# A change to a kernel

A Trainium2 kernel in Tile for eight cores. Each change is traced through the code before it is run; then its result is given, and at the end why.

## The inputs

From the reference program:

~~~python
kernel_name = 'mk_prb_d2_jaxref_r8_3f05f6'
~~~

The reference program's inputs, by name, type and shape, before any split over the cores:

~~~text
L0_attn_x: bfloat16 [2, 512, 256]
L0_attn_Wq: bfloat16 [128, 256]
L0_attn_Wk: bfloat16 [128, 256]
L0_attn_Wv: bfloat16 [256, 256]
L0_attn_Wo: bfloat16 [256, 256]
L0_ffn_gate_w: bfloat16 [64, 256]
L0_ffn_w1: bfloat16 [64, 176, 256]
L0_ffn_w2: bfloat16 [64, 256, 176]
L0_ffn_w3: bfloat16 [64, 176, 256]
L0_ffn_sw1: bfloat16 [352, 256]
L0_ffn_sw2: bfloat16 [256, 352]
L0_ffn_sw3: bfloat16 [352, 256]
L1_attn_time_maa_k: bfloat16 [1, 1, 256]
L1_attn_time_maa_v: bfloat16 [1, 1, 256]
L1_attn_time_maa_r: bfloat16 [1, 1, 256]
L1_attn_time_maa_g: bfloat16 [1, 1, 256]
L1_attn_time_decay: bfloat16 [32, 1]
L1_attn_time_faaaa: bfloat16 [32, 1]
L1_attn_Wr: bfloat16 [256, 256]
L1_attn_Wk: bfloat16 [256, 256]
L1_attn_Wv: bfloat16 [256, 256]
L1_attn_Wg: bfloat16 [256, 256]
L1_attn_Wo: bfloat16 [256, 256]
L1_attn_gamma: bfloat16 [256]
L1_attn_beta: bfloat16 [256]
L1_ffn_w_fc: bfloat16 [640, 256]
L1_ffn_w_proj: bfloat16 [256, 640]
~~~

## The kernel

This version passes the check below. Parts that the changes do not touch are left out, as marked.

~~~python
import numpy as np
import ml_dtypes
import concourse.bass as bass
from concourse import mybir
from concourse.kernels.custom_comms import mesh
ALL = ("core_a", "core_b", "hbm")
BF = mybir.dt.bfloat16
F32 = mybir.dt.float32
F16 = mybir.dt.float16
I32 = mybir.dt.int32
U16 = mybir.dt.uint16
OP = mybir.AluOpType
AF = mybir.ActivationFunctionType
AX = mybir.AxisListType
GRP = [list(range(8))]
def input_shard_spec():
    return {
        "L0_attn_x": ("core_a", ("core_b", "hbm"), None),
        "L0_attn_Wq": (ALL, None),
        "L0_attn_Wk": (ALL, None),
        "L0_attn_Wv": (ALL, None),
        "L0_attn_Wo": (None, ALL),
        "L0_ffn_w1": (ALL, None, None),
        "L0_ffn_w2": (ALL, None, None),
        "L0_ffn_w3": (ALL, None, None),
    }
def _cols(parts):
    table, at, o = [], {}, 0
    for name, a in parts:
        table.append(a)
        at[name] = (o, o + a.shape[1])
        o += a.shape[1]
    return np.concatenate(table, axis=1), at
NW = 376
def _consts():
    p = np.arange(128)
    z = lambda n: np.zeros((128, n), np.float32)
    arr = z(NW)
# ... lines 39 to 48 left out
    for e in range(64):
        arr[64 + e, 288 + e] = 1
    for h in range(16):
        arr[h, 360 + h] = 1
    own = z(NW)
    for e in range(8):
        own[e, 352 + e] = 1
    sel = z(16)
    for r in range(64):
        sel[r, (r % 32) // 4 * 2 + r // 32] = 1
    rows64 = (p < 64)[:, None]
    b1, at1 = _cols([("ident", np.eye(128)), ("arr", arr), ("own", own[:, 352:360])])
    b2, at2 = _cols([
        ("tri", (p[:, None] <= p[None, :]) * 1.0),
        ("ones", np.ones((128, 128))),
        ("BD", (p[:, None] // 8 == p[None, :] // 8) * 1.0),
        ("CE", np.eye(128) - (p[:, None] // 8 == p[None, :] // 8) * 0.125),
        ("sel", sel),
        ("hm4", (p[:, None] % 4 == np.arange(4)) * 1.0),
        ("hd", (p[:, None] // 32 == np.arange(4)) * 1.0),
        ("m64x", np.repeat((p[:, None] % 32 == np.arange(32)) * rows64 * 1.0, 32, axis=1)),
    ])
    f16, at16 = _cols([
        ("b16", np.tile(np.repeat(np.arange(16.0), 8), (128, 1))),
        ("a8", np.tile(np.repeat(np.arange(8.0) - 64, 8), (128, 1))),
        ("tokp1", np.repeat(p[:, None] + 258.0 * np.arange(8)[None] + 1, 64, axis=1)),
        ("ee", np.tile((p[:, None] % 8 == np.arange(8)) * 1.0, (1, 8))),
        ("rep", (p[:, None] // 8 == p[None, :] % 16) * 1.0),
        ("bb", (p[:, None] // 8 == np.arange(16)) * 1.0),
        ("se", (p[:, None] % 8 == np.arange(8)) * 1.0),
    ])
    j = p % 64
    i = np.arange(64)
    f, fat = _cols([
        ("iota_p", p[:, None] * 1.0),
        ("niota_p", -p[:, None] * 1.0),
        ("iota4", np.tile(np.arange(4.0), (128, 1))),
        ("D", np.maximum(i[None] - j[:, None] - 1, 0) * 1.0),
        ("NEG", (i[None] <= j[:, None]) * 30000.0),
        ("I64", (i[None] == j[:, None]) * 1.0),
        ("iota128", np.tile(np.arange(128.0), (128, 1))),
        ("m63", -(63.0 - j[:, None])),
        ("m127", -(127.0 - p[:, None])),
        ("rmask", ((p[:, None] // 8) % 4 == np.arange(4)) * 1.0),
    ])
    core = np.zeros((8, 17), np.float32)
    for c in range(8):
        for r in range(8):
            if r // 4 == c // 4 and r < c:
                core[c, r] = 128.0 * (c - 1 - r)
                core[c, 8 + r] = 1.0
        core[c, 16] = 1.0 if c % 4 else 0.0
    bt = ml_dtypes.bfloat16
    return (b1.astype(bt), at1, b2.astype(bt), at2, f16.astype(np.float16), at16, f.astype(np.float32), fat, core)
def bc(ap, axis, n):
    a = ap.unsqueeze(axis)
    s = list(a.shape)
    s[axis] = n
    return a.to_broadcast(s)
def kernel(tc, ins, outs):
    nc = tc.nc
    out = outs[0]
    V, S, P, T = nc.vector, nc.scalar, nc.gpsimd, nc.tensor
    pid = nc.sync.partition_id()
    pid_p = nc.gpsimd.partition_id()
# ... lines 114 to 119 left out
    x_f = ins["L0_attn_x"].rearrange("b s d -> (b s) d")
    def mm(o, l, r, start=True, stop=True):
        return T.matmul(o, l, r, start=start, stop=stop, skip_group_check=True)
    with tc.tile_pool(name="sb", bufs=1) as sb, tc.tile_pool(name="ps", bufs=4, space=bass.MemoryType.PSUM) as ps, \
            tc.tile_pool(name="wk", bufs=2) as wk:
        def st(shape, dt=BF, name=None):
            return sb.tile(shape, dt, name=name)
        NB = {"acc": 2, "bcc": 2, "e": 2, "h": 2}
        def pst(shape, dt=F32, tag="h", name=None):
            return ps.tile(shape, dt, tag=tag, name=name or "ps_" + tag, bufs=NB[tag])
        xo = st([128, 258], name="xo")
# ... lines 131 to 133 left out
        w128 = st([128, 256], name="w128")
# ... lines 135 to 138 left out
        g8 = st([8, 256], name="g8")
        nc.sync.dma_start(out=g8[:], in_=ins["L0_ffn_gate_w"][bass.ds(pid * 8, 8), :])
        cb2 = st(list(b2_np.shape), name="cb2")
        nc.sync.dma_start(out=cb2[:], in_=b2_d[:])
        ch = st(list(h_np.shape), F16, name="ch")
        nc.sync.dma_start(out=ch[:], in_=h_d[:])
        cf = st(list(f_np.shape), F32, name="cf")
        def C(name):
            if name in at1:
                a, b = at1[name]
                return cb1[:, a:b]
            a, b = at2[name]
            return cb2[:, a:b]
        def Ch(name):
            a, b = ath[name]
            return ch[:, a:b]
        def Cf(name):
            a, b = fat[name]
            return cf[:, a:b]
        tdb = st([128, 32], name="tdb")
        ub = st([128, 32], name="ub")
        tdc = st([128, 2], name="tdc")
        wo32 = st([128, 2, 32], name="wo32")
        core = st([128, 17], F32, name="core")
        maa = st([128, 4, 2], name="maa")
        gam = st([128, 256], name="gam")
        bet = st([128, 256], name="bet")
        w1T = st([128, 2, 1408], name="w1T")
        w3T = st([128, 2, 1408], name="w3T")
        w2TB = st([128, 1, 2048], name="w2TB")
        w2TA = st([128, 1, 2048], name="w2TA")
# ... lines 170 to 183 left out
        nc.sync.dma_start_transpose(out=sw3T[:], in_=ins["L0_ffn_sw3"][:])
        for k, c0 in enumerate((0, 128, 224)):
            nc.sync.dma_start_transpose(out=sw2T[:, k:k + 1], in_=ins["L0_ffn_sw2"][:, c0:c0 + 128])
        WT = {}
# ... lines 188 to 191 left out
        nc.sync.dma_start(out=wvn[:], in_=ins["L1_attn_Wv"].rearrange("(t p) d -> p t d", p=128))
        nc.sync.dma_start(out=core[:], in_=core_d[bass.ds(pid, 1), :].to_broadcast([128, 17]))
        nc.sync.dma_start(out=gam[:], in_=ins["L1_attn_gamma"][:].unsqueeze(0).to_broadcast([128, 256]))
        nc.sync.dma_start(out=bet[:], in_=ins["L1_attn_beta"][:].unsqueeze(0).to_broadcast([128, 256]))
        zero = st([128, 1], F32, name="zero")
        eps0 = st([128, 1], F32, name="eps0")
        V.memset(zero[:], 0.0)
        half = st([128, 1], F32, name="half")
        P.memset(half[:], 0.5)
        V.memset(eps0[:], 1e-5)
        eps1 = st([128, 1], F32, name="eps1")
        V.memset(eps1[:], 1e-5 * 144)
        wz = st([128, 512], name="wz")
        V.memset(wz[:], 0.0)
        dume = st([128, 1], F32, name="dume")
        S.activation(out=dume[:], in_=zero[:], func=AF.Sqrt)
        XA = st([128, 8 + 8 * 258], name="XA")
        V.memset(XA[:, 0:8], 0.0)
        XB = XA[:, 8:].rearrange("p (r f) -> p r f", f=258)
        vb = st([128, 2, 16, 2, 8], name="vb")
        VL = st([128, 8, 2, 3, 4], name="VL")
        oT = [st([128, 513], name="oT%d" % b) for b in range(2)]
        idx = st([128, 64], U16, name="idx")
        W2R = st([128, 4, 512], name="W2R")
        DX = st([128, 32, 32], name="DX")
        Q = st([128, 512], name="Q")
        Ap = st([128, 4, 32], name="Ap")
        Ac = st([128, 4, 32], name="Ac")
        ident = C("ident")
        pe_order = tc.manual_schedule(engines={mybir.EngineType.PE, mybir.EngineType.DVE, mybir.EngineType.Activation})
        pe_order.__enter__()
        LG = [pst([128, 4, 88], tag="bcc", name="LG") for _ in range(2)]
        PK = pst([64, 512], tag="acc", name="PK")
        PQ = pst([64, 512], tag="acc", name="PQ")
        def warm(n, o):
            for _ in range(n):
                mm(o, wz[:, 0:o.shape[0]], wz[:, 0:o.shape[-1]])
        warm(11, PQ[:])
        bst = st([128, 6], F32, name="bst")
        mv = st([128, 2], F32, name="mv")
        rstd = st([128, 1], F32, name="rstd")
        xn0 = st([128, 256], name="xn0")
        xs = st([128, 258], name="xs")
        def logits(t):
            for dt in range(2):
                mm(LG[t // 4][:, t % 4], XB[:, t, 128 * dt:128 * dt + 128], wT[:, dt, 288:376],
                   t % 4 == 0 and dt == 0, t % 4 == 3 and dt == 1)
        V.bn_stats(out=bst[:], in_=xo[:, 0:256])
        V.bn_aggr(out=mv[:], in_=bst[:])
        S.activation(out=rstd[:], in_=mv[:, 1:2], func=AF.Sqrt, bias=eps0[:])
        pv = pst([128, 2], tag="e", name="pv")
        for dt in range(2):
            mm(pv[:, dt:dt + 1], xo[:, dt * 128:(dt + 1) * 128], ident[:, 127:128], dt == 0, dt == 1)
        S.copy(xs[:, 256:258], pv[:])
        V.reciprocal(rstd[:], rstd[:])
        V.tensor_scalar(out=xn0[:], in0=xo[:, 0:256], scalar1=mv[:, 0:1], scalar2=rstd[:, 0:1], op0=OP.subtract, op1=OP.mult)
        pt = pst([128, 2, 128], BF, tag="e", name="pt")
        for dt in range(2):
            T.transpose(pt[:, dt], xn0[:, dt * 128:(dt + 1) * 128], ident)
        V.tensor_copy(out=xs[:, 0:256], in_=pt[:].rearrange("p a b -> p (a b)"))
        with tc.collective(replica_groups=GRP, shared_outs=[XB], sems=1) as cc:
            (recv,) = cc.sems
            inc = cc.remote_dma_broadcast_einops(XB, xs[:], remote_sem=recv, repeat="R p f -> S p R f")
            sent0 = cc.last_trigger
            cc.wait_inc(recv, inc, acquire=[XB])
        sent0 = getattr(sent0, "ins", sent0)
        with tc.issue_after(sent0):
            iota_s = st([128, 512], I32, name="iota_s")
            P.iota(iota_s[:], pattern=[[1, 512]], base=0, channel_multiplier=0)
            tokrow = st([128, 1025], F16, name="tokrow")
            P.iota(tokrow[:, 1:1025].rearrange("p (t k) -> p t k", t=8), pattern=[[258, 8], [1, 128]], base=1, channel_multiplier=0, allow_small_or_imprecise_dtypes=True)
            P.memset(tokrow[:, 0:1], -1.0)
            P.dma_start(out=tdb[:], in_=ins["L1_attn_time_decay"][:].rearrange("h o -> o h").to_broadcast([128, 32]))
            P.dma_start(out=ub[:], in_=ins["L1_attn_time_faaaa"][:].rearrange("h o -> o h").to_broadcast([128, 32]))
            for ct in range(2):
                P.dma_start(out=tdc[:, ct:ct + 1], in_=ins["L1_attn_time_decay"][16 * ct:16 * ct + 16, :].to_broadcast([16, 8]))
            P.dma_start(out=wo32[:], in_=ins["L0_attn_Wo"].rearrange("(t p) i -> p t i", p=128))
            for k, n in enumerate("rkvg"):
                P.dma_start(out=maa[:, k], in_=ins["L1_attn_time_maa_" + n].rearrange("a b (t p) -> p (a b t)", p=128))
            P.memset(vb[:], 0.0)
            P.memset(W2R[:], 0.0)
            P.memset(DX[64:128], 0.0)
            P.memset(Q[64:128], 0.0)
            P.memset(Ap[64:128], 0.0)
            P.memset(Ac[64:128], 0.0)
            WoT = st([128, 256], name="WoT")
            P.memset(WoT[:], 0.0)
            for b in range(2):
                P.memset(oT[b][:], 0.0)
        wT = st([128, 2, NW], name="wT")
        small = []
        for dt in range(2):
            pw = pst([128, NW], name="pw")
            mm(pw[:], w128[:, dt * 128:(dt + 1) * 128], C("arr"), True, False)
            mm(pw[:, 352:360], g8[:, dt * 128:(dt + 1) * 128], C("own")[0:8], False, True)
            small.append((wT[:, dt], pw[:]))
        S.copy(*small[0])
        S.copy(*small[1])
        S.activation(out=dume[:], in_=zero[:], func=AF.Exp)
        warm(14, PQ[:])
        logits(0)
        logits(1)
        logits(2)
        logits(3)
        logits(4)
        logits(5)
        logits(6)
        logits(7)
        def proj(o, c0):
            n = 0
            for b in range(2):
                for dt in range(2):
                    mm(o[:].rearrange("p (a t) -> p a t", a=4), wT[:, dt, c0 + 64 * b:c0 + 64 * b + 64], XB[:, 4 * b:4 * b + 4, 128 * dt:128 * dt + 128], n == 0, n == 3)
                    n += 1
        proj(PK, 0)
        m8 = st([128, 8, 8], F32, name="m8")
        nm = st([128, 8], F32, name="nm")
        mask = st([128, 8, 8], BF, name="mask")
        exo = st([128, 8, 8], F32, name="exo")
        exj = st([128, 64], F32, name="exj")
        ssum = st([128, 8], F32, name="ssum")
        gate = st([128, 8, 8], F16, name="gate")
        qm = st([128, 8, 16], U16, name="qm")
        for hf in range(2):
            h4 = slice(4 * hf, 4 * hf + 4)
            for t in range(4):
                V.max(out=m8[:, 4 * hf + t], in_=LG[hf][:, t, 0:64])
            V.tensor_tensor(out=mask[:, h4], in0=LG[hf][:, :, 64:72], in1=m8[:, h4, 5:6].to_broadcast([128, 4, 8]), op=OP.is_ge)
        V.tensor_scalar_mul(nm[:], m8[:, :, 0], -1.0)
        for hf in range(2):
            h4 = slice(4 * hf, 4 * hf + 4)
            V.tensor_tensor(out=exo[:, h4], in0=LG[hf][:, :, 64:72], in1=m8[:, h4, 0:1].to_broadcast([128, 4, 8]), op=OP.subtract)
            V.tensor_scalar(out=qm[:, h4], in0=LG[hf][:, :, 72:88], scalar1=0.0, scalar2=None, op0=OP.is_gt)
            for t in range(4 * hf, 4 * hf + 4):
                last_ex = S.activation(out=exj[:], in_=LG[hf][:, t % 4, 0:64], func=AF.Exp, bias=nm[:, t:t + 1], accum_out=ssum[:, t:t + 1])
        S.activation(out=exo[:], in_=exo[:], func=AF.Exp)
        mkf = mask[:].rearrange("p t e -> p (t e)")
        CN = pst([128, 64], name="CN")
        mm(CN[:], C("tri"), mkf, True, False)
        for t in range(7):
            mm(CN[:, (t + 1) * 8:].rearrange("p (a e) -> p a e", e=8), C("ones"), bc(mask[:, t], 1, 7 - t), False, t == 6)
        proj(PQ, 128)
        vp = pst([128, 2, 32, 4], tag="e", name="vp")
        for t in range(8):
            for dt in range(2):
                mm(vp[:, t // 4, :, t % 4], XB[:, t, 128 * dt:128 * dt + 128], wT[:, dt, 256:288], t == 0 and dt == 0, t == 7 and dt == 1)
        posi = st([128, 64], I32, name="posi")
        ab = st([128, 2, 64], I32, name="ab")
        abh = st([128, 2, 8, 8], F16, name="abh")
        V.scalar_tensor_tensor(out=posi[:], in0=CN[:], scalar=-1025.0, in1=mkf, op0=OP.add, op1=OP.mult)
        V.tensor_scalar(out=ab[:, 0], in0=posi[:], scalar1=4, scalar2=None, op0=OP.arith_shift_right)
        V.tensor_scalar(out=ab[:, 1], in0=posi[:], scalar1=15, scalar2=None, op0=OP.bitwise_and)
        V.tensor_copy(out=abh[:].rearrange("p v t e -> p v (t e)"), in_=ab[:])
        A01 = st([128, 8, 64], F16, name="A01")
        Av = st([128, 2, 8, 64], F16, name="Av")
        B01 = st([128, 8, 128], F16, name="B01")
        V.tensor_tensor(out=A01[:].rearrange("p t (a e) -> p t a e", a=8), in0=bc(abh[:, 0], 2, 8),
                        in1=bc(Ch("a8").rearrange("p (a e) -> p a e", a=8), 1, 8), op=OP.is_equal)
        V.tensor_tensor(out=Av[:, 0], in0=A01[:], in1=Ch("tokp1").rearrange("p (t c) -> p t c", t=8), op=OP.mult)
        V.tensor_tensor(out=B01[:].rearrange("p t (b e) -> p t b e", b=16), in0=bc(abh[:, 1], 2, 16),
                        in1=bc(Ch("b16").rearrange("p (b e) -> p b e", b=16), 1, 8), op=OP.is_equal)
        WM = pst([128, 512], tag="bcc", name="WM")
        warm(1, WM[:])
        LV = pst([128, 64], name="LV")
        for t in range(8):
            mm(LV[:], B01[:, t], Av[:, 0, t], t == 0, t == 7)
        LM = st([128, 2, 64], F16, name="LM")
        kp = st([64, 512], F32, name="kp")
        V.scalar_tensor_tensor(out=kp[:].bitcast(I32), in0=PK[:].bitcast(I32), scalar=-512, in1=iota_s[0:64], op0=OP.bitwise_and, op1=OP.bitwise_or)
        V.tensor_tensor(out=LM[:, 0], in0=LV[:], in1=Ch("ee"), op=OP.mult)
        IW = pst([128, 64], name="IW")
        mm(IW[:], Ch("rep"), LM[:, 0])
        RH = st([128, 8, 16], name="RH")
        V.tensor_tensor(out=RH[:], in0=B01[:].rearrange("p t (b e) -> p t b e", e=8)[:, :, :, 7], in1=bc(A01[:, :, 63], 2, 16), op=OP.mult)
        V.tensor_copy(out=idx[:].rearrange("p (e a) -> p a e", a=8), in_=IW[:].rearrange("p (a e) -> p a e", a=8))
        S.activation(out=Q[0:64], in_=PQ[:], func=AF.Relu)
        vS = st([128, 2, 4, 32], name="vS")
        S.copy(vS[:].rearrange("p b g k -> p (b g k)"), vp[:].rearrange("p b k c -> p (b k c)"))
        XE = st([128, 2, 1024], name="XE")
        for dt in range(2):
            last_gather = P.indirect_copy(XE[:, dt, 0:1008], XA[:, 7 + 128 * dt:1942 + 128 * dt], idx[:, 0:63], True)
        xn = st([128, 8, 256], name="xn")
        for t0 in range(0, 8, 2):
            ptx = pst([128, 2, 256], BF, tag="acc", name="ptx")
            for t in range(2):
                for dt in range(2):
                    T.transpose(ptx[:, t, 128 * dt:128 * dt + 128], XB[:, t0 + t, 128 * dt:128 * dt + 128], ident)
            S.copy(xn[:, t0:t0 + 2], ptx[:])
        RM = pst([128, 2, 16], name="RM")
        for t in range(8):
            for dt in range(2):
                mm(RM[:, dt], xn[:, t, dt * 128:(dt + 1) * 128], RH[:, t], t == 0 and dt == 0, t == 7 and dt == 1)
        S.copy(XE[:, :, 1008:1024], RM[:])
        warm(8, WM[:])
        tk = st([64, 32], F32, name="tk")
        def extremes(r):
            V.max(out=tk[:, 8 * r:8 * r + 8], in_=kp[:])
            if r < 3:
                V.match_replace(out=kp[:], in_to_replace=tk[:, 8 * r:8 * r + 8], in_values=kp[:], imm_value=-3.0e38)
        extremes(0)
        V.reciprocal(ssum[:], ssum[:])
        P.tensor_mul(gate[:], exo[:], bc(ssum[:], 2, 8))
        P.tensor_tensor(out=Av[:, 1].rearrange("p t (a e) -> p t a e", a=8), in0=A01[:].rearrange("p t (a e) -> p t a e", a=8),
                        in1=bc(gate[:], 2, 8), op=OP.mult)
        for r, e0 in ((slice(64, 128), 1), (slice(0, 48), 0)):
            S.copy(W2R[r, :, 256 * e0:256 * e0 + 256], (w2TB if e0 else w2TA)[r, 0].rearrange("p (a e d) -> p e a d", e=2, d=256)[:, e0])
        extremes(1)
        extremes(2)
        ye = st([128, 8, 256], name="ye")
        G = st([128, 8, 1025], name="G")
        YS = st([128, 8, 258], name="YS")
# ... lines 403 to 419 left out
        def act_tanh(pr):
            th = wk.tile([128, 3, 128], F32, tag="th", name="th")
            S.activation(out=th[:], in_=live[pr][0][:], func=AF.Tanh, scale=0.5)
            live[pr].append(th)
            if pr < 3:
                b = wk.tile([128, 3, 128], BF, tag="b", name="b")
                S.copy(b[:], live[pr][1][:])
                live[pr][1] = b
        def act_dve(pr):
            pa, pb_, th = live[pr]
            V.scalar_tensor_tensor(out=th[:], in0=th[:], scalar=1.0, in1=pa[:], op0=OP.add, op1=OP.mult)
            h = wk.tile([128, 3, 128], BF, tag="h", name="h")
            (P if pr < 3 else V).tensor_tensor(out=h[:], in0=th[:], in1=pb_[:], op=OP.mult)
            live[pr] = h
        def act(pr):
            act_tanh(pr)
            act_dve(pr)
        def onehot(e):
            V.tensor_scalar(out=G[:, e], in0=tokrow[:], scalar1=vs[:, 0, e:e + 1], scalar2=None, op0=OP.is_equal)
        ys_ = {}
        def down(pr, now=True):
            h = live[pr]
            e0, e1 = 2 * pr, 2 * pr + 1
            y_ps = pst([128, 2, 256], name="y_ps")
            mm(y_ps[:].rearrange("p a b -> p (a b)"), h[:, 2], W2R[:, pr], True, False)
            mm(y_ps[:, 0], h[:, 0], w2TB[:, 0, e0 * 256:(e0 + 1) * 256], False, False)
            mm(y_ps[:, 1], h[0:112, 1], w2TA[0:112, 0, e1 * 256:(e1 + 1) * 256], False, True)
            ys_[pr] = y_ps
            if now:
                scaled(pr)
        def scaled(pr):
            for e in (2 * pr, 2 * pr + 1):
                S.activation(out=ye[:, e], in_=ys_[pr][:, e % 2], func=AF.Copy, scale=vs[:, 1, e:e + 1])
        def scatter(e, q):
            for t in (2 * q, 2 * q + 1):
                mm(Y[q][:, t % 2], G[:, e, 1 + 128 * t:129 + 128 * t], ye[:, e], t % 2 == 0 and e == 0, False)
        warm(3, WM[:])
        up(0)
        act_tanh(0)
        with tc.issue_after(last_ex.ins):
            gamh = st([128, 256], F32, name="gamh")
            beth = st([128, 256], F32, name="beth")
            maf = st([128, 4, 2], F32, name="maf")
            P.tensor_copy(out=maf[:], in_=maa[:])
            prev = (pid_p + 7) % 8
            P.tensor_copy(out=xo[:, 256:258], in_=XB[:, bass.ds(prev, 1), 256:258].rearrange("p o d -> p (o d)"))
            XO = st([128, 2, 129], name="XO")
            P.tensor_copy(out=XO[:, :, 1:129], in_=XB[:, bass.ds(pid_p, 1), 0:256].rearrange("p o (d t) -> p (o d) t", d=2))
            P.tensor_copy(out=XO[:, :, 0:1], in_=XB[:, bass.ds(prev, 1), 127:256:128].rearrange("p o d -> p d o"))
            Eb = st([128, 32], F32, name="Eb")
            S.activation(out=Eb[:], in_=tdb[:], func=AF.Exp)
            P.tensor_scalar_min(Eb[:], Eb[:], 200.0)
            Ec = st([128, 2], F32, name="Ec")
            S.activation(out=Ec[:], in_=tdc[:], func=AF.Exp)
            P.tensor_scalar(out=Ec[:], in0=Ec[:], scalar1=200.0, scalar2=-1.0, op0=OP.min, op1=OP.mult)
            am = st([128, 2], F32, name="am")
# ... lines 476 to 480 left out
        O = st([128, 16, 128], name="O")
        cq = st([128, 16, 4], name="cq")
        cm = st([128, 16, 4, 4], name="cm")
        T1 = st([128, 16, 2, 16], F32, name="T1")
        VLv = VL[:].rearrange("p g k j h -> p (g k) j h")
        P.tensor_copy(out=VLv[:, :, 0], in_=bc(C("hd"), 1, 16))
        pgs = {}
        def arg_exp(b, hf, i):
            pe_ = pst([128, 2, 256], tag="acc", name="pe_")
            for j in range(2):
                g0 = 16 * b + 8 * i + 4 * j
                mm(pe_[:, j], DX[:, g0:g0 + 4].rearrange("p a b -> p (a b)"), Q[:, 256 * hf:256 * hf + 256])
            pg = wk.tile([128, 2, 256], BF, tag="pg", name="pg", bufs=8)
            pgs[b, hf, i] = pg
            return S.activation(out=pg[:], in_=pe_[:], func=AF.Exp)
        def spread(i):
            pb = pst([128, 4, 128], tag="acc" if i else "bcc", name="pb")
            for k in range(4):
                mm(pb[:, k], sel[:, 4 * i + k:4 * i + k + 1].to_broadcast([128, 128]), Ap[:].rearrange("p a b -> p (a b)"))
            Oi = O[:, 4 * i:4 * i + 4]
            if i == 1:
                Oa = wk.tile([128, 512], BF, tag="Oa", name="Oa", bufs=1)
                S.activation(out=Oa[:], in_=pb[:].rearrange("p a b -> p (a b)"), func=AF.Abs, bias=Cf("niota_p"))
                S.activation(out=Oi.rearrange("p a b -> p (a b)"), in_=Oa[:], func=AF.Relu, scale=-1.0, bias=1.0)
            else:
                V.tensor_scalar(out=Oi, in0=pb[:], scalar1=Cf("iota_p"), scalar2=None, op0=OP.is_equal)
        def values(b):
            g8_ = slice(8 * b, 8 * b + 8)
            VG = pst([128, 8, 2, 16], name="VG")
            for gk in range(8):
                mm(VG[:, gk], O[:, 8 * b + gk], vS[:, b, gk // 2])
            V.tensor_tensor(out=T1[:, g8_], in0=VG[:], in1=bc(cm[:, g8_].rearrange("p k h c -> p k (h c)"), 2, 2), op=OP.mult)
            with nc.allow_low_precision(reason="exact one-hot selection"):
                V.reduce_sum(out=VLv[:, g8_, 1:3], in_=T1[:, g8_].rearrange("p k d (h c) -> p k d h c", c=4), axis=AX.X)
        pend = []
        def finish(b, hf, ATT):
            AT = ATT[:].rearrange("p b (g k j h) -> p (b g) k j h", g=4, k=2, j=3)
            t2 = slice(4 * b + 2 * hf, 4 * b + 2 * hf + 2)
            nd = wk.tile([128, 8, 3, 4], F32, tag="nd", name="nd")
            S.copy(nd[:], AT[:, :, 1])
            V.copy_predicated(out=nd[:], mask=bc(qm[:, t2].rearrange("p t (g h) -> p (t g) h", g=4), 2, 3), data=AT[:, :, 0])
            rec = wk.tile([128, 8, 4], F32, tag="rec", name="rec")
            V.reciprocal(rec[:], nd[:, :, 0])
            o = wk.tile([128, 8, 4, 2], BF, tag="o", name="o")
            V.tensor_tensor(out=o[:].rearrange("p x h d -> p x d h"), in0=nd[:, :, 1:3], in1=bc(rec[:], 2, 2), op=OP.mult)
            def close():
                po = pst([32, 2, 128], BF, tag="e", name="po")
                for k in range(2):
                    T.transpose(po[:, k], o[:, 4 * k:4 * k + 4].rearrange("p x h d -> p (x h d)"), ident)
                S.copy(oT[b][0:32, 1 + 256 * hf:257 + 256 * hf].rearrange("p (k t) -> p k t", k=2), po[:])
            pend.append(close)
        def contract(b, hf):
            ATT = pst([128, 2, 96], name="ATT")
            for gg in range(4):
                for k in range(2):
                    mm(ATT[:, k, 24 * gg:24 * gg + 24], pgs[b, hf, gg // 2][:, gg % 2, 128 * k:128 * k + 128],
                       VL[:, 4 * b + gg].rearrange("p k j h -> p (k j h)"))
            finish(b, hf, ATT)
# ... lines 539 to 553 left out
        V.tensor_scalar(out=kf[:].bitcast(I32), in0=ti_, scalar1=-512, scalar2=None, op0=OP.bitwise_and)
        V.tensor_scalar(out=pi[:], in0=ti_, scalar1=127, scalar2=None, op0=OP.bitwise_and)
        V.tensor_scalar(out=de[:], in0=kf[:], scalar1=kf[:, 0:1], scalar2=None, op0=OP.subtract)
        V.tensor_scalar(out=ci[:], in0=ti_, scalar1=511, scalar2=7, op0=OP.bitwise_and, op1=OP.logical_shift_right)
        dx = V.tensor_tensor(out=DX[0:64], in0=bc(de[:], 1, 32), in1=C("m64x")[0:64].rearrange("p (a b) -> p a b", a=32), op=OP.mult)
        V.tensor_tensor(out=LM[:, 1], in0=LV1[:], in1=Ch("ee"), op=OP.mult)
        LD = st([128, 2, 8], F16, name="LD")
# ... lines 561 to 569 left out
        V.tensor_tensor(out=Ap[0:64], in0=bc(pi[:], 1, 4), in1=bc(hm, 2, 32), op=OP.mult)
        V.tensor_tensor(out=Ac[0:64], in0=bc(ci[:], 1, 4), in1=bc(hm, 2, 32), op=OP.mult)
        down(0, False)
        arg_exp(0, 1, 0)
        VS = pst([128, 2, 8], name="VS")
# ... lines 575 to 577 left out
        V.tensor_copy(out=vs[:, 0], in_=VS[:, 0])
# ... lines 579 to 582 left out
        CI = pst([128, 16], name="CI")
        mm(CI[:], Ac[:].rearrange("p a b -> p (a b)"), sel)
        V.tensor_tensor(out=cq[:], in0=bc(CI[:], 2, 4), in1=bc(Cf("iota4"), 1, 16), op=OP.is_equal)
        cm_i = P.tensor_tensor(out=cm[:], in0=bc(cq[:], 2, 4), in1=bc(bc(C("hd"), 1, 16), 3, 4), op=OP.mult)
        with tc.issue_after(cm_i.ins):
# ... lines 588 to 595 left out
            TM = st([128, 4, 4, 64], name="TM")
            UI = st([128, 16, 64], name="UI")
# ... lines 598 to 609 left out
        Y = [pst([128, 2, 256], tag="bcc", name="Y") for _ in range(2)]
# ... lines 611 to 635 left out
        V.tensor_copy(out=WoT[0:32].rearrange("p (t i) -> p t i", t=2), in_=pwo[:])
# ... lines 637 to 644 left out
        S.activation(out=TMf, in_=arg[:], func=AF.Exp, scale=-1.0)
        junk = st([128, 1280], name="junk")
        S.activation(out=junk[:], in_=wfcT[:].rearrange("p a b -> p (a b)"), func=AF.Abs, accum_out=am[:, 0:1])
# ... lines 648 to 651 left out
        def bulk(q, e0, e1):
            for e in range(e0, e1):
                scatter(e, q)
        def project(q):
            for t in (2 * q, 2 * q + 1):
                mm(Y[q][:, t % 2], oT[t // 4][:, 1 + 128 * (t % 4):129 + 128 * (t % 4)], WoT[:], False, True)
            return (V.tensor_copy if q in (1, 2) else S.copy)(YS[:, 2 * q:2 * q + 2, 0:256], Y[q][:])
# ... lines 659 to 667 left out
        def mixed(n):
            for dt in range(2):
                P.tensor_scalar(out=Wm[n][:, dt], in0=WT[n][:, dt], scalar1=maf[:, "rkvg".index(n), dt:dt + 1], scalar2=None, op0=OP.mult)
            return P.tensor_tensor(out=W1[n][:], in0=WT[n][:], in1=Wm[n][:], op=OP.subtract)
# ... lines 672 to 676 left out
        S.activation(out=junk[:], in_=wpjT[:].rearrange("p a b -> p (a b)"), func=AF.Abs, accum_out=am[:, 1:2])
        PKd = st([128, 32], F32, name="PKd")
        PKl = st([128, 32], F32, name="PKl")
        S.activation(out=PKl[:], in_=Eb[:], func=AF.Exp, scale=Cf("m127"))
        S.activation(out=PKd[:], in_=Eb[:], func=AF.Exp, scale=Cf("m63"))
# ... lines 682 to 687 left out
        for ct in range(2):
# ... lines 689 to 692 left out
        YB = pst([128, 2, 8], tag="e", name="YB")
# ... lines 694 to 699 left out
        V.tensor_copy(out=YS[:, :, 256:258].rearrange("p s t -> p t s"), in_=YB[:])
        bulk(3, 7, 8)
        project(3)
        YR = st([128, 8, 258], name="YR")
        with tc.issue_after(last_pool.ins):
            P.memset(YR[:, :, 256:257], 0.0)
            with tc.collective(replica_groups=GRP, shared_outs=[YR[:]], sems=1) as cc:
                (recv,) = cc.sems
                inc = cc.remote_dma_broadcast_einops(YR[:], YS[:], remote_sem=recv, rearrange="R p S f -> S p R f")
                sent = cc.last_trigger
                cc.wait_inc(recv, inc, acquire=[YR[:]])
        inv = st([128, 128], F32, name="inv")
        P.memset(inv[:], 1.0 / 256)
# ... lines 713 to 722 left out
        S.activation(out=sth[:], in_=ha[:], func=AF.Tanh, scale=0.5)
# ... lines 724 to 729 left out
        V.tensor_scalar(out=m1[:], in0=maf[:, 2], scalar1=-1.0, scalar2=1.0, op0=OP.mult, op1=OP.add)
        WV = pst([128, 2, 256], name="WV")
# ... lines 732 to 739 left out
        V.tensor_scalar(out=amt[:], in0=AMp[:], scalar1=1.0 / 163840, scalar2=1e-5, op0=OP.mult, op1=OP.max)
# ... lines 741 to 743 left out
        def ternary(k, w, join):
            hi = st([128, 1280], name="hi%d" % k)
            lo = st([128, 1280], name="lo%d" % k)
            wf = w[:].rearrange("p a b -> p (a b)")
            V.tensor_scalar(out=hi[:], in0=wf, scalar1=thr[:, 0, k:k + 1], scalar2=None, op0=OP.is_gt)
            def low():
                V.tensor_scalar(out=lo[:], in0=wf, scalar1=thr[:, 1, k:k + 1], scalar2=-1.0, op0=OP.is_lt, op1=OP.mult)
            def both():
                low()
                V.tensor_tensor(out=hi[:], in0=hi[:], in1=lo[:], op=OP.add)
            wq.append((hi, lo))
            return both if join else low
        join0 = ternary(0, wfcT, True)
        V.scalar_tensor_tensor(out=sth[:], in0=sth[:], scalar=1.0, in1=ha[:], op0=OP.add, op1=OP.mult)
        V.scalar_tensor_tensor(out=hs[:], in0=sth[:], scalar=0.5, in1=hb[:], op0=OP.mult, op1=OP.mult)
# ... lines 759 to 764 left out
        S.activation(out=dume[:], in_=eps0[:], func=AF.Sqrt)
# ... lines 766 to 785 left out
        V.bn_stats(out=bs1[:], in_=X1[:, 0:256])
        V.bn_aggr(out=mv1[:], in_=bs1[:])
        S.copy(xe4[:, 0:2], X1[:, 256:258])
        S.activation(out=xe4[:, 2:4], in_=X1[:, 256:258], func=AF.Square)
        S.activation(out=rs1[:, 0:1], in_=mv1[:, 1:2], func=AF.Sqrt, bias=eps0[:])
        MB = pst([128, 2], tag="e", name="MB")
# ... lines 792 to 803 left out
        V.scalar_tensor_tensor(out=vv[:, 1:2], in0=mb[:, 0:1], scalar=mb[:, 0:1], in1=mb[:, 1:2], op0=OP.mult, op1=OP.subtract)
        S.activation(out=rs1[:, 1:2], in_=vv[:, 1:2], func=AF.Sqrt, scale=-1.0, bias=eps0[:])
        V.tensor_copy(out=xT[:, 1, 1:129], in_=pt1[1][:])
        V.tensor_scalar(out=xc[:], in0=xe4[:, 0:2], scalar1=mb[:, 0:1], scalar2=core[:, 16:17], op0=OP.subtract, op1=OP.mult)
        S.activation(out=dume[:], in_=eps0[:], func=AF.Tanh)
        warm(2, W2[:])
        V.reciprocal(rs1[:, 1:2], rs1[:, 1:2])
        V.tensor_scalar(out=xT[:, :, 0:1], in0=xc[:].unsqueeze(2), scalar1=rs1[:, 1:2], scalar2=None, op0=OP.mult)
        def tok(o, n):
            for a, (w, c) in enumerate(((W1[n], 1), (Wm[n], 0))):
                for dt in range(2):
                    mm(o, xT[:, dt, c:c + 128], w[:, dt], a == 0 and dt == 0, a == 1 and dt == 1)
        KP = pst([128, 256], tag="bcc", name="KP")
        VP = pst([128, 256], tag="acc", name="VP")
# ... lines 818 to 829 left out
        V.tensor_tensor(out=hv(kd[:]), in0=hv(KP[:]), in1=bc(PKl[:], 2, 8), op=OP.mult)
        RK = pst([128, 2, 2, 128], tag="bcc", name="RK")
        def chan(rk, n):
            for ct in range(2):
                for a, (w, c) in enumerate(((W1[n], 1), (Wm[n], 0))):
                    for dt in range(2):
                        mm(RK[:, rk, ct], w[:, dt, 128 * ct:128 * ct + 128], xT[:, dt, c:c + 128],
                           rk == 1 and ct == 0 and a == 0 and dt == 0, rk == 0 and ct == 1 and a == 1 and dt == 1)
        chan(1, "k")
        SL = pst([128, 2, 128], name="SL")
        for ct in range(2):
            mm(SL[:, ct], kd[:, ct * 128:(ct + 1) * 128], vsb[:, ct * 128:(ct + 1) * 128])
        V.tensor_tensor(out=hv(kd0[:]), in0=hv(KP[0:64]), in1=bc(PKd[0:64], 2, 8), op=OP.mult)
        chan(0, "r")
        SM = st([128, 2, 128], F32, name="SM")
        V.tensor_tensor(out=SM[:], in0=SL[:], in1=bc(C("BD"), 1, 2), op=OP.mult)
        Ls = st([128, 2, 8], F32, name="Ls")
        V.reduce_sum(out=Ls[:], in_=SM[:].rearrange("p a (h d) -> p a d h", d=8), axis=AX.X)
        SR = st([128, 8, 16], F32, name="SR")
        mesh.tile_mesh_einops_device(tc, SR[:], Ls[:].rearrange("p t d -> p (t d)"), repeat="R p f -> S p R f", replica_groups=GRP)
        SL0 = pst([128, 2, 128], name="SL0")
        for ct in range(2):
# ... lines 852 to 865 left out
        P.tensor_tensor(out=rw[:], in0=rT[:], in1=P1[:], op=OP.mult)
        P.tensor_tensor(out=rw0[:], in0=rT[:, :, 64:128], in1=P1[:, :, 0:64], op=OP.mult)
        V.tensor_tensor(out=S0[:], in0=SL0[:], in1=bc(C("BD"), 1, 2), op=OP.mult)
# ... lines 869 to 872 left out
        GP = pst([128, 256], tag="acc", name="GP")
# ... lines 874 to 877 left out
        S.activation(out=gt[:], in_=GP[:], func=AF.Tanh, scale=0.5)
# ... lines 879 to 881 left out
        P.tensor_tensor(out=gt[:], in0=gt[:], in1=gp[:], op=OP.mult)
        P.tensor_tensor(out=gb[:], in0=gt[:], in1=beth[:], op=OP.mult)
        P.tensor_tensor(out=gg_[:], in0=gt[:], in1=gamh[:], op=OP.mult)
        att = st([128, 4, 4, 2, 64], name="att")
        def intra(q):
            pa = pst([128, 2, 2, 2, 64], tag="e", name="pa")
            for ct in range(2):
                for c in range(2):
                    for hh in range(2):
                        mm(pa[64 * hh:64 * hh + 64, ct, :, c, :], kT[32 * q:32 * q + 32, ct, 64 * c:64 * c + 64],
                           rm[32 * q:32 * q + 32, ct, hh::2, 64 * c:64 * c + 64], ct == 0 and c == 0, ct == 1 and c == 1)
            if q == 1:
                pc = wk.tile([128, 2, 2, 2, 64], BF, tag="pc", name="pc", bufs=1)
                S.copy(pc[:], pa[:])
                pa = pc
            V.tensor_tensor(out=att[:, q], in0=pa[:].rearrange("p a b c i -> p (a b) c i"), in1=bc(TM[:, q], 2, 2), op=OP.mult)
        YI = pst([128, 256], tag="bcc", name="YI")
        OUT = pst([128, 256], tag="acc", name="OUT")
        open_ = [True]
        def idle(n):
            for _ in range(n):
                mm(OUT[:], wz[:, 0:128], wz[:, 0:256], open_[0], False)
                open_[0] = False
        def mix_out(q):
            for k in range(4):
                hp = (k // 2) * 8 + q * 2 + k % 2
                for c in range(2):
                    mm(YI[64 * c:64 * c + 64, 16 * hp:16 * hp + 16], att[:, q, k, c], vbf[:, c, 16 * hp:16 * hp + 16], q == 0 and k == 0, q == 3)
        h2 = st([128, 5, 128], name="h2")
        hr = st([128, 5, 128], F32, name="hr")
        def ffn(k0, k1):
            hp = pst([128, k1 - k0, 128], name="hp")
            for k in range(k0, k1):
                for dt in range(2):
                    mm(hp[:, k - k0], wfq[:, dt, 128 * k:128 * k + 128], xT[:, dt, 1:129], k == k0 and dt == 0, k == k1 - 1 and dt == 1)
            S.activation(out=hr[:, k0:k1], in_=hp[:], func=AF.Relu)
            S.activation(out=h2[:, k0:k1], in_=hr[:, k0:k1], func=AF.Square, scale=s2[:, 0:1])
        intra(0)
        intra(1)
        S.activation(out=dume[:], in_=eps0[:], func=AF.Sqrt)
        ffn(0, 4)
        SC = st([128, 2, 8, 8], F32, name="SC")
        SI = st([128, 2, 8], F32, name="SI")
        for ct in range(2):
            V.tensor_tensor(out=SC[:, ct], in0=SR[:, :, 8 * ct:8 * ct + 8].rearrange("p r d -> p d r"), in1=bc(coef[:, ct], 1, 8), op=OP.mult)
        intra(2)
        V.reduce_sum(out=SI[:], in_=SC[:], axis=AX.X)
        SB = st([128, 2, 16, 8], name="SB")
        V.tensor_tensor(out=SB[:], in0=bc(SI[:], 2, 16), in1=bc(C("BD").rearrange("p (h d) -> p h d", d=8), 1, 2), op=OP.mult)
# ... lines 931 to 934 left out
        for ct in range(2):
# ... lines 936 to 938 left out
        for ct in range(2):
# ... lines 940 to 948 left out
        S.activation(out=sq[:], in_=YI[:], func=AF.Square, scale=0.125 ** 0.5)
        ffn(4, 5)
        pgb = pst([128, 2, 128], BF, name="pgb")
        for ct in range(2):
            T.transpose(pgb[:, ct], gb[:, ct * 128:(ct + 1) * 128], ident)
        gbT = st([128, 2, 128], name="gbT")
        V.reduce_sum(out=gv[:], in_=sq[:].rearrange("p (h d) -> p h d", d=8), axis=AX.X)
        S.activation(out=gr[:], in_=gv[:], func=AF.Sqrt, bias=eps1[:])
# ... lines 957 to 961 left out
        for ct in range(2):
# ... lines 963 to 966 left out
        for ct in range(2):
# ... lines 968 to 972 left out
        for ct in range(2):
# ... lines 974 to 977 left out
        EV = st([128, 8, 256], name="EV")
        o_r = out.rearrange("b s d -> (b s) d").rearrange("(t p) d -> p t d", p=128)
        parts = [slice(32 * k, 32 * k + 32) for k in range(4)]
        with tc.collective(replica_groups=GRP, shared_outs=[EV[h] for h in parts], sems=4) as cc:
            incs = [cc.remote_dma_broadcast_einops(EV[h], fin[h], remote_sem=sm, repeat="R p f -> S p R f")
                    for h, sm in zip(parts, cc.sems)]
            for h, sm, inc in zip(parts, cc.sems, incs):
                cc.wait_inc(sm, inc, acquire=[EV[h]])
        for k, h in enumerate(parts):
            (nc.scalar if k % 2 else nc.sync).dma_start(out=o_r[h], in_=EV[h])
~~~

## The check

Each version is built for the chip and then run in the instruction-level simulator with its race detector on. The run must end, and the outputs must be finite and agree with the reference within bounds. A version can fail by a data race, a semaphore race, a deadlock, NaN or inf, wrong values, a read of memory that it has not written, or a refusal by the build. The simulator fills memory that was never written with NaN and refuses most reads of bytes that still belong to an earlier tile. Tile gives a tile its slot at its first write; tiles of one tag take their slots in the order in which the code first writes them, while other ready work may be reordered; a deadlock over slots is found when the kernel is built.

## Change 1, to the kernel above

~~~diff
--- before.py
+++ after.py
@@ -71,7 +71,7 @@
     f16, at16 = _cols([
         ("b16", np.tile(np.repeat(np.arange(16.0), 8), (128, 1))),
         ("a8", np.tile(np.repeat(np.arange(8.0) - 64, 8), (128, 1))),
-        ("tokp1", np.repeat(p[:, None] + 258.0 * np.arange(8)[None] + 1, 64, axis=1)),
+        ("tokp1", np.repeat(p[:, None] + 128.0 * np.arange(8)[None] + 1, 64, axis=1)),
         ("ee", np.tile((p[:, None] % 8 == np.arange(8)) * 1.0, (1, 8))),
         ("rep", (p[:, None] // 8 == p[None, :] % 16) * 1.0),
         ("bb", (p[:, None] // 8 == np.arange(16)) * 1.0),
@@ -163,6 +163,99 @@
         maa = st([128, 4, 2], name="maa")
         gam = st([128, 256], name="gam")
         bet = st([128, 256], name="bet")
+        zero = st([128, 1], F32, name="zero")
+        eps0 = st([128, 1], F32, name="eps0")
+        V.memset(zero[:], 0.0)
+        half = st([128, 1], F32, name="half")
+        P.memset(half[:], 0.5)
+        V.memset(eps0[:], 1e-5)
+        eps1 = st([128, 1], F32, name="eps1")
+        V.memset(eps1[:], 1e-5 * 144)
+        wz = st([128, 512], name="wz")
+        V.memset(wz[:], 0.0)
+        dume = st([128, 1], F32, name="dume")
+        S.activation(out=dume[:], in_=zero[:], func=AF.Sqrt)
+        XB_ = st([128, 8, 258], name="XB")
+        XB = XB_[:]
+        xnT = st([128, 2, 1026], name="xnT")
+        V.memset(xnT[:, :, 0:1], 0.0)
+        vb = st([128, 2, 16, 2, 8], name="vb")
+        VL = st([128, 8, 2, 3, 4], name="VL")
+        oT = [st([128, 513], name="oT%d" % b) for b in range(2)]
+        idx = st([128, 64], U16, name="idx")
+        W2R = st([128, 4, 512], name="W2R")
+        DX = st([128, 32, 32], name="DX")
+        Q = st([128, 512], name="Q")
+        Ap = st([128, 4, 32], name="Ap")
+        Ac = st([128, 4, 32], name="Ac")
+        ident = C("ident")
+        pe_order = tc.manual_schedule(engines={mybir.EngineType.PE, mybir.EngineType.DVE, mybir.EngineType.Activation})
+        pe_order.__enter__()
+        LG = [pst([128, 4, 88], tag="bcc", name="LG") for _ in range(2)]
+        PK = pst([64, 512], tag="acc", name="PK")
+        PQ = pst([64, 512], tag="acc", name="PQ")
+        def warm(n, o):
+            for _ in range(n):
+                mm(o, wz[:, 0:o.shape[0]], wz[:, 0:o.shape[-1]])
+        warm(11, PQ[:])
+        bst = st([128, 6], F32, name="bst")
+        mv = st([128, 2], F32, name="mv")
+        rstd = st([128, 1], F32, name="rstd")
+        xn0 = xnT[:, 0, 2:258]
+        xs = st([128, 258], name="xs")
+        def logits(t):
+            for dt in range(2):
+                mm(LG[t // 4][:, t % 4], XB[:, t, 128 * dt:128 * dt + 128], wT[:, dt, 288:376],
+                   t % 4 == 0 and dt == 0, t % 4 == 3 and dt == 1)
+        V.bn_stats(out=bst[:], in_=xo[:, 0:256])
+        V.bn_aggr(out=mv[:], in_=bst[:])
+        S.activation(out=rstd[:], in_=mv[:, 1:2], func=AF.Sqrt, bias=eps0[:])
+        pv = pst([128, 2], tag="e", name="pv")
+        for dt in range(2):
+            mm(pv[:, dt:dt + 1], xo[:, dt * 128:(dt + 1) * 128], ident[:, 127:128], dt == 0, dt == 1)
+        S.copy(xs[:, 256:258], pv[:])
+        V.reciprocal(rstd[:], rstd[:])
+        V.tensor_scalar(out=xn0[:], in0=xo[:, 0:256], scalar1=mv[:, 0:1], scalar2=rstd[:, 0:1], op0=OP.subtract, op1=OP.mult)
+        pt = pst([128, 2, 128], BF, tag="e", name="pt")
+        for dt in range(2):
+            T.transpose(pt[:, dt], xn0[:, dt * 128:(dt + 1) * 128], ident)
+        V.tensor_copy(out=xs[:, 0:256], in_=pt[:].rearrange("p a b -> p (a b)"))
+        with tc.collective(replica_groups=GRP, shared_outs=[XB], sems=1) as cc:
+            (recv,) = cc.sems
+            inc = cc.remote_dma_broadcast_einops(XB, xs[:], remote_sem=recv, repeat="R p f -> S p R f")
+            sent0 = cc.last_trigger
+            cc.wait_inc(recv, inc, acquire=[XB])
+        sent0 = getattr(sent0, "ins", sent0)
+        with tc.issue_after(sent0):
+            iota_s = st([128, 512], I32, name="iota_s")
+            P.iota(iota_s[:], pattern=[[1, 512]], base=0, channel_multiplier=0)
+            tokrow = st([128, 1025], F16, name="tokrow")
+            P.iota(tokrow[:, 1:1025], pattern=[[1, 1024]], base=1, channel_multiplier=0, allow_small_or_imprecise_dtypes=True)
+            P.memset(tokrow[:, 0:1], -1.0)
+            P.dma_start(out=tdb[:], in_=ins["L1_attn_time_decay"][:].rearrange("h o -> o h").to_broadcast([128, 32]))
+            P.dma_start(out=ub[:], in_=ins["L1_attn_time_faaaa"][:].rearrange("h o -> o h").to_broadcast([128, 32]))
+            for ct in range(2):
+                P.dma_start(out=tdc[:, ct:ct + 1], in_=ins["L1_attn_time_decay"][16 * ct:16 * ct + 16, :].to_broadcast([16, 8]))
+            P.dma_start(out=wo32[:], in_=ins["L0_attn_Wo"].rearrange("(t p) i -> p t i", p=128))
+            for k, n in enumerate("rkvg"):
+                P.dma_start(out=maa[:, k], in_=ins["L1_attn_time_maa_" + n].rearrange("a b (t p) -> p (a b t)", p=128))
+            P.memset(vb[:], 0.0)
+            P.memset(W2R[:], 0.0)
+            P.memset(DX[64:128], 0.0)
+            P.memset(Q[64:128], 0.0)
+            P.memset(Ap[64:128], 0.0)
+            P.memset(Ac[64:128], 0.0)
+            WoT = st([128, 256], name="WoT")
+            P.memset(WoT[:], 0.0)
+            for b in range(2):
+                P.memset(oT[b][:], 0.0)
+        wT = st([128, 2, NW], name="wT")
+        small = []
+        for dt in range(2):
+            pw = pst([128, NW], name="pw")
+            mm(pw[:], w128[:, dt * 128:(dt + 1) * 128], C("arr"), True, False)
+            mm(pw[:, 352:360], g8[:, dt * 128:(dt + 1) * 128], C("own")[0:8], False, True)
+            small.append((wT[:, dt], pw[:]))
         w1T = st([128, 2, 1408], name="w1T")
         w3T = st([128, 2, 1408], name="w3T")
         w2TB = st([128, 1, 2048], name="w2TB")
@@ -193,98 +286,6 @@
         nc.sync.dma_start(out=core[:], in_=core_d[bass.ds(pid, 1), :].to_broadcast([128, 17]))
         nc.sync.dma_start(out=gam[:], in_=ins["L1_attn_gamma"][:].unsqueeze(0).to_broadcast([128, 256]))
         nc.sync.dma_start(out=bet[:], in_=ins["L1_attn_beta"][:].unsqueeze(0).to_broadcast([128, 256]))
-        zero = st([128, 1], F32, name="zero")
-        eps0 = st([128, 1], F32, name="eps0")
-        V.memset(zero[:], 0.0)
-        half = st([128, 1], F32, name="half")
-        P.memset(half[:], 0.5)
-        V.memset(eps0[:], 1e-5)
-        eps1 = st([128, 1], F32, name="eps1")
-        V.memset(eps1[:], 1e-5 * 144)
-        wz = st([128, 512], name="wz")
-        V.memset(wz[:], 0.0)
-        dume = st([128, 1], F32, name="dume")
-        S.activation(out=dume[:], in_=zero[:], func=AF.Sqrt)
-        XA = st([128, 8 + 8 * 258], name="XA")
-        V.memset(XA[:, 0:8], 0.0)
-        XB = XA[:, 8:].rearrange("p (r f) -> p r f", f=258)
-        vb = st([128, 2, 16, 2, 8], name="vb")
-        VL = st([128, 8, 2, 3, 4], name="VL")
-        oT = [st([128, 513], name="oT%d" % b) for b in range(2)]
-        idx = st([128, 64], U16, name="idx")
-        W2R = st([128, 4, 512], name="W2R")
-        DX = st([128, 32, 32], name="DX")
-        Q = st([128, 512], name="Q")
-        Ap = st([128, 4, 32], name="Ap")
-        Ac = st([128, 4, 32], name="Ac")
-        ident = C("ident")
-        pe_order = tc.manual_schedule(engines={mybir.EngineType.PE, mybir.EngineType.DVE, mybir.EngineType.Activation})
-        pe_order.__enter__()
-        LG = [pst([128, 4, 88], tag="bcc", name="LG") for _ in range(2)]
-        PK = pst([64, 512], tag="acc", name="PK")
-        PQ = pst([64, 512], tag="acc", name="PQ")
-        def warm(n, o):
-            for _ in range(n):
-                mm(o, wz[:, 0:o.shape[0]], wz[:, 0:o.shape[-1]])
-        warm(11, PQ[:])
-        bst = st([128, 6], F32, name="bst")
-        mv = st([128, 2], F32, name="mv")
-        rstd = st([128, 1], F32, name="rstd")
-        xn0 = st([128, 256], name="xn0")
-        xs = st([128, 258], name="xs")
-        def logits(t):
-            for dt in range(2):
-                mm(LG[t // 4][:, t % 4], XB[:, t, 128 * dt:128 * dt + 128], wT[:, dt, 288:376],
-                   t % 4 == 0 and dt == 0, t % 4 == 3 and dt == 1)
-        V.bn_stats(out=bst[:], in_=xo[:, 0:256])
-        V.bn_aggr(out=mv[:], in_=bst[:])
-        S.activation(out=rstd[:], in_=mv[:, 1:2], func=AF.Sqrt, bias=eps0[:])
-        pv = pst([128, 2], tag="e", name="pv")
-        for dt in range(2):
-            mm(pv[:, dt:dt + 1], xo[:, dt * 128:(dt + 1) * 128], ident[:, 127:128], dt == 0, dt == 1)
-        S.copy(xs[:, 256:258], pv[:])
-        V.reciprocal(rstd[:], rstd[:])
-        V.tensor_scalar(out=xn0[:], in0=xo[:, 0:256], scalar1=mv[:, 0:1], scalar2=rstd[:, 0:1], op0=OP.subtract, op1=OP.mult)
-        pt = pst([128, 2, 128], BF, tag="e", name="pt")
-        for dt in range(2):
-            T.transpose(pt[:, dt], xn0[:, dt * 128:(dt + 1) * 128], ident)
-        V.tensor_copy(out=xs[:, 0:256], in_=pt[:].rearrange("p a b -> p (a b)"))
-        with tc.collective(replica_groups=GRP, shared_outs=[XB], sems=1) as cc:
-            (recv,) = cc.sems
-            inc = cc.remote_dma_broadcast_einops(XB, xs[:], remote_sem=recv, repeat="R p f -> S p R f")
-            sent0 = cc.last_trigger
-            cc.wait_inc(recv, inc, acquire=[XB])
-        sent0 = getattr(sent0, "ins", sent0)
-        with tc.issue_after(sent0):
-            iota_s = st([128, 512], I32, name="iota_s")
-            P.iota(iota_s[:], pattern=[[1, 512]], base=0, channel_multiplier=0)
-            tokrow = st([128, 1025], F16, name="tokrow")
-            P.iota(tokrow[:, 1:1025].rearrange("p (t k) -> p t k", t=8), pattern=[[258, 8], [1, 128]], base=1, channel_multiplier=0, allow_small_or_imprecise_dtypes=True)
-            P.memset(tokrow[:, 0:1], -1.0)
-            P.dma_start(out=tdb[:], in_=ins["L1_attn_time_decay"][:].rearrange("h o -> o h").to_broadcast([128, 32]))
-            P.dma_start(out=ub[:], in_=ins["L1_attn_time_faaaa"][:].rearrange("h o -> o h").to_broadcast([128, 32]))
-            for ct in range(2):
-                P.dma_start(out=tdc[:, ct:ct + 1], in_=ins["L1_attn_time_decay"][16 * ct:16 * ct + 16, :].to_broadcast([16, 8]))
-            P.dma_start(out=wo32[:], in_=ins["L0_attn_Wo"].rearrange("(t p) i -> p t i", p=128))
-            for k, n in enumerate("rkvg"):
-                P.dma_start(out=maa[:, k], in_=ins["L1_attn_time_maa_" + n].rearrange("a b (t p) -> p (a b t)", p=128))
-            P.memset(vb[:], 0.0)
-            P.memset(W2R[:], 0.0)
-            P.memset(DX[64:128], 0.0)
-            P.memset(Q[64:128], 0.0)
-            P.memset(Ap[64:128], 0.0)
-            P.memset(Ac[64:128], 0.0)
-            WoT = st([128, 256], name="WoT")
-            P.memset(WoT[:], 0.0)
-            for b in range(2):
-                P.memset(oT[b][:], 0.0)
-        wT = st([128, 2, NW], name="wT")
-        small = []
-        for dt in range(2):
-            pw = pst([128, NW], name="pw")
-            mm(pw[:], w128[:, dt * 128:(dt + 1) * 128], C("arr"), True, False)
-            mm(pw[:, 352:360], g8[:, dt * 128:(dt + 1) * 128], C("own")[0:8], False, True)
-            small.append((wT[:, dt], pw[:]))
         S.copy(*small[0])
         S.copy(*small[1])
         S.activation(out=dume[:], in_=zero[:], func=AF.Exp)
@@ -317,6 +318,9 @@
             for t in range(4):
                 V.max(out=m8[:, 4 * hf + t], in_=LG[hf][:, t, 0:64])
             V.tensor_tensor(out=mask[:, h4], in0=LG[hf][:, :, 64:72], in1=m8[:, h4, 5:6].to_broadcast([128, 4, 8]), op=OP.is_ge)
+        def compact(dt):
+            S.copy(xnT[:, dt, 1:1025].rearrange("p (r t) -> p r t", r=8), XB[:, :, 128 * dt:128 * dt + 128])
+        compact(0)
         V.tensor_scalar_mul(nm[:], m8[:, :, 0], -1.0)
         for hf in range(2):
             h4 = slice(4 * hf, 4 * hf + 4)
@@ -325,6 +329,7 @@
             for t in range(4 * hf, 4 * hf + 4):
                 last_ex = S.activation(out=exj[:], in_=LG[hf][:, t % 4, 0:64], func=AF.Exp, bias=nm[:, t:t + 1], accum_out=ssum[:, t:t + 1])
         S.activation(out=exo[:], in_=exo[:], func=AF.Exp)
+        compact(1)
         mkf = mask[:].rearrange("p t e -> p (t e)")
         CN = pst([128, 64], name="CN")
         mm(CN[:], C("tri"), mkf, True, False)
@@ -369,7 +374,7 @@
         S.copy(vS[:].rearrange("p b g k -> p (b g k)"), vp[:].rearrange("p b k c -> p (b k c)"))
         XE = st([128, 2, 1024], name="XE")
         for dt in range(2):
-            last_gather = P.indirect_copy(XE[:, dt, 0:1008], XA[:, 7 + 128 * dt:1942 + 128 * dt], idx[:, 0:63], True)
+            last_gather = P.indirect_copy(XE[:, dt, 0:1008], xnT[:, dt, 0:1025], idx[:, 0:63], True)
         xn = st([128, 8, 256], name="xn")
         for t0 in range(0, 8, 2):
             ptx = pst([128, 2, 256], BF, tag="acc", name="ptx")
@@ -464,8 +469,7 @@
             prev = (pid_p + 7) % 8
             P.tensor_copy(out=xo[:, 256:258], in_=XB[:, bass.ds(prev, 1), 256:258].rearrange("p o d -> p (o d)"))
             XO = st([128, 2, 129], name="XO")
-            P.tensor_copy(out=XO[:, :, 1:129], in_=XB[:, bass.ds(pid_p, 1), 0:256].rearrange("p o (d t) -> p (o d) t", d=2))
-            P.tensor_copy(out=XO[:, :, 0:1], in_=XB[:, bass.ds(prev, 1), 127:256:128].rearrange("p o d -> p d o"))
+            P.tensor_copy(out=XO[:], in_=xnT[:, :, bass.ds(pid_p * 128, 129)])
             Eb = st([128, 32], F32, name="Eb")
             S.activation(out=Eb[:], in_=tdb[:], func=AF.Exp)
             P.tensor_scalar_min(Eb[:], Eb[:], 200.0)
~~~

### Trace

1. The diff in order:
   - `tokp1`: the per-block step goes from 258 to 128; this is a host f16 table of shape [128, 512].
   - The block from `zero` to `small.append` moves above `w1T`, so it now precedes the weight tiles and their sync loads.
   - Inside the block, `XA` (2072 columns) becomes `XB_` [128, 8, 258] plus `xnT` [128, 2, 1026]; columns 0 of `xnT` are memset; `xn0` becomes the view `xnT[:, 0, 2:258]`.
   - The `tokrow` iota becomes 1..1024.
   - `compact(0)` and `compact(1)` are added on ScalarE.
   - The `indirect_copy` source becomes `xnT[:, dt, 0:1025]`.
   - The two `XO` copies become one, at `pid_p * 128`.
   - No PSUM tag or semaphore count changes.

2. Names in the moved block. It uses `xo`, `w128`, `g8`, `tdb`, `ub`, `tdc`, `wo32`, `maa`, `cb1` through `C`, and `ins`. Of these, `xo`, `w128`, `g8`, `tdb`, `ub`, `tdc`, `wo32` and `maa` have a printed `st` above the new position. The definition of `cb1` is in an unprinted stretch before `C`, which the diff does not move. `logits` reads `wT` by closure, and its first call follows `wT = st(...)`. Nothing named in the moved lines is first made at `w1T` or below. The lines left out between `w1T` and `wvn` are mostly weight set-up that now comes later; their readers, such as `up(0)` and the `W2R` copies, remain later still.

3. Does moving the transposing loads past the collective create a cycle or an unsafe overlap? `nc.sync.dma_start_transpose(out=sw3T[:], ...)` is now traced after `remote_dma_broadcast_einops(XB, xs[:], ...)`. The Trainium skill, in Debugging Trainium Hangs, warns that transposes in flight with remote writes can hang the DMA rings. Tile serializes transposes against remote-DMA sends, so the new trace order makes the transposes the later party. The send needs `xs`, which comes from `xo`, `ident` and two small PSUM tiles; none of these needs a transposed weight. No core's first send therefore waits on its transposes, and the edge points only one way. The later send of `YS`, for instance, follows the consumers of the expert weights `w1T` and `w3T` anyway.

4. Who writes `XB` before it is read? Formerly an 8-column memset touched the same tile; now the collective is the first writer. The broadcast repeats `p f -> S p R f`, giving eight slots of 258 columns, all of `XB_`. `cc.wait_inc(recv, inc, acquire=[XB])` orders the readers. `EV` at the end is likewise first written by its collective. `XB` is still a three-dimensional AP, so `XB[:, t, ...]` and `bass.ds(prev, 1)` index as before.

5. Is `xn0` safe as a view of a buffer that gets overwritten? The DVE `tensor_scalar` writes columns 2..257 of half 0, and two PE transposes read them. Then `compact(0)` writes columns 1..1024 of that half. These overlap, so Tile's access tracking gives the WAW and WAR waits. The transposes are long before `compact(0)` in PE order: `xs` depends on them, `XB` on `xs`, and `compact(0)` on `XB`. `xn0[:]` on an AP is ordinary indexing, and its byte offset of 4 suits bf16. No printed line reads `xn0` after the two transposes. Overwriting loses nothing there.

6. Coverage of `xnT`. The memset writes column 0 in both halves. For `compact(dt)`, the output `[128, 8, 128]` receives `XB[:, :, 128*dt:128*dt+128]`, also `[128, 8, 128]`. Block r=0 lands in columns 1..128, r=3 in 385..512 and r=7 in 897..1024. Column 1025 remains unwritten. The gather views 0..1024. `XO` reads 0..128 on core 0, 512..640 on core 4 and 896..1024 on core 7. None touches column 1025, so no NaN enters.

7. Do the gather indices agree with the new layout? Token (r, p) has table value p + 128r + 1: 1 at (0,0), 513 at (4,0), 1024 at (7,127). In `xnT` that token is column 1 + 128r + p, the same number. Values up to 1024 are exact in f16. An empty slot sums to 0 and fetches the zero column. The `idx` path is one-hot sums through `LV`, `LM` and `rep`, unaffected by magnitude. The largest index, 1024, is inside 1025 columns.

8. The scatter side compares `tokrow` with `vs[:, 0, e:e+1]`, which descends from the same value set. `P.iota(tokrow[:, 1:1025], pattern=[[1, 1024]], base=1)` gives column 1+128t+p the value 128t+p+1, matching the table. `G[:, e, 1 + 128 * t:129 + 128 * t]` picks token block t. An empty 0 matches neither -1 nor 1..1024. Some of the lines forming `vs` are left out; the printed producers and consumers share one coding.

9. Is `XO` the same tensor? The new columns 1..128 are core c's tokens for both halves. Column 0 is global token 128c-1: for c=4, column 512 is token 511, the last of core 3, exactly `prev`. For c=0 it is now zero instead of core 7's last token. Only a masked use tolerates that difference: `core[:, 16:17]` is 0 for c%4 == 0 and multiplies `xc`, which supplies `xT[:, :, 0:1]`. The consumer of `XO` itself is left out, but sequence starts discard the previous-token value there. The value is finite in either case.

10. Queue order of the added copies. In ScalarE order `compact(0)` waits for `XB`, then the Exps wait for `nm`; `compact(1)` follows. Neither copy needs GpSimd or a later PE result. The gather and the `XO` copy wait for both copies through Tile's edges. ScalarE may read and write SBUF, and the GpSimd operands are SBUF only. The source for `XO` at a register offset has shape [128, 2, 129], equal to the output.

11. Space: `XA` 4144 and `xn0` 512 bytes go; 4128 and 4104 come, a net 3576 bytes per partition before padding. The full total cannot be formed with tiles left out. PSUM allocation order is the same, since the moved `pw` tiles keep their place among the printed PSUM tiles.

12. The riskiest new access is the gather from `xnT` under recoded indices. It is closed by the column equality 1 + 128r + p together with `V.memset(xnT[:, :, 0:1], 0.0)`. The remaining doubts are the unseen space total and unseen uses of the old 258 coding. The forecast is a pass.

Verdict before the run: it passes the check (chance of passing: 83 in 100).

### Result

The version passed the check.

## Why change 1 passed

A near version read memory that it had not written, or went out of bounds:

~~~text
concourse.bass_interp.WorkerFailure: Worker process crashed during simulation: 1 (exit code 1), 2 (exit code 1), 3 (exit code 1), 4 (exit code 1), 5 (exit code 1), 6 (exit code 1), 7 (exit code 1), 8 (exit code 1)
Worker 1 raised RuntimeError: Attempt to read data for sbuf tensor xnT_144 (id: 28) accessed memory that's partially uninitialized
(The other workers' errors are in this exception's `raised`, and on stderr.)
~~~

From that version to this one:

~~~diff
--- before.py
+++ after.py
@@ -319,4 +319,7 @@
                 V.max(out=m8[:, 4 * hf + t], in_=LG[hf][:, t, 0:64])
             V.tensor_tensor(out=mask[:, h4], in0=LG[hf][:, :, 64:72], in1=m8[:, h4, 5:6].to_broadcast([128, 4, 8]), op=OP.is_ge)
+        def compact(dt):
+            S.copy(xnT[:, dt, 1:1025].rearrange("p (r t) -> p r t", r=8), XB[:, :, 128 * dt:128 * dt + 128])
+        compact(0)
         V.tensor_scalar_mul(nm[:], m8[:, :, 0], -1.0)
         for hf in range(2):
@@ -327,4 +330,5 @@
                 last_ex = S.activation(out=exj[:], in_=LG[hf][:, t % 4, 0:64], func=AF.Exp, bias=nm[:, t:t + 1], accum_out=ssum[:, t:t + 1])
         S.activation(out=exo[:], in_=exo[:], func=AF.Exp)
+        compact(1)
         mkf = mask[:].rearrange("p t e -> p (t e)")
         CN = pst([128, 64], name="CN")
@@ -379,6 +383,4 @@
                     T.transpose(ptx[:, t, 128 * dt:128 * dt + 128], XB[:, t0 + t, 128 * dt:128 * dt + 128], ident)
             S.copy(xn[:, t0:t0 + 2], ptx[:])
-        for dt in range(2):
-            S.copy(xnT[:, dt, 1:1025].rearrange("p (r t) -> p r t", r=8), XB[:, :, 128 * dt:128 * dt + 128])
         RM = pst([128, 2, 16], name="RM")
         for t in range(8):
~~~

The riskiest point is who fills `xnT` before the GpSimd gather reads it. `V.memset(xnT[:, :, 0:1], 0.0)` gives column 0 of both halves, and `xn0` gives only columns 2..257 of half 0. The rest of columns 1..1024 comes from `compact(0)` and `compact(1)`. Both now stand in the code before `last_gather = P.indirect_copy(XE[:, dt, 0:1008], xnT[:, dt, 0:1025], idx[:, 0:63], True)`, so the gather depends on them as earlier writers. The deciding rule comes from the code and from how Tile tracks accesses: a read waits only for writes traced before it.

The near version has the same copies, but in a loop after the gather and after the `xn` transposes. There the gather's source had column 1 and columns 258..1024 of half 0 unwritten, and all of half 1 but column 0. Tile would order those copies behind the gather's read. The message names `xnT_144` as "partially uninitialized", which fits; it does not name the reading instruction, but among the reads of `xnT` only the gather takes columns that no earlier line had written: the transposes read the written columns of `xn0`, and the `XO` copy stands after the loop of copies.

The values agree as well: the token of block r, row p sits in column 1 + 128r + p, which is both its `tokp1` value and its `tokrow` value. Column 1025 is written by nothing and read by neither the gather nor `XO`.

The trace in hindsight. Step 6 decided it, listing the writers and extents of `xnT`, and step 10 placed both copies ahead of the gather; neither said outright that their place in the code is what matters, which the near version shows. Steps 7 and 8 recount correctly: 1, 513 and 1024 are the columns of the tokens named. Step 11's 4128 + 4104 - 4144 - 512 = 3576 bytes is right. Steps 8, 9 and 11 rested on left-out lines: the forming of `vs`, the consumer of `XO`, and the space total. The pass settles these for the simulator. Step 3's overlap of transposes with remote writes stays open on a chip, not run.

To carry over. When a gather is moved from a received buffer to a compacted copy, check that every column in its source view is written by code that stands before the gather, not merely somewhere in the kernel.
